# A change to a kernel

A Trainium2 kernel in raw Bass. Each change is traced through the code before it is run; then its result is given, and at the end why.

## The inputs

From the reference program:

~~~python
kernel_name = 'mk_decoder_preln_d1_seqx_r8_6f096d'
~~~

The reference program's inputs, by name, type and shape:

~~~text
x: float32 [4, 256, 256]
ctx_1024: float32 [4, 256, 128]
L0_attn_attn_norm_w: float32 [256]
L0_attn_ffn_norm_w: float32 [256]
L0_attn_qkv_w: float32 [768, 256]
L0_attn_o_w: float32 [256, 256]
L0_attn_ffn_up_w: float32 [1024, 256]
L0_attn_ffn_down_w: float32 [256, 512]
L0_xattn_Wq: float32 [128, 128]
L0_xattn_bq: float32 [128]
L0_xattn_Wk: float32 [128, 128]
L0_xattn_bk: float32 [128]
L0_ffn_w_gate: float32 [1024, 256]
L0_ffn_w_up: float32 [1024, 256]
L0_ffn_w_down: float32 [256, 1024]
~~~

## The kernel

This version passes the check below. Parts that the changes do not touch are left out, as marked.

~~~python
from contextlib import ExitStack
import numpy as np
import concourse.bass as bass
from concourse import mybir
F32 = mybir.dt.float32
BF16 = mybir.dt.bfloat16
I16 = mybir.dt.int16
ALU = mybir.AluOpType
ACT = mybir.ActivationFunctionType
AX = mybir.AxisListType
P = 128
B, S, H = 4, 256, 256
CTX = 128
TOK = B * S
TILES = TOK // P
HC = H // P
NH, HD, BT = 16, 16, 32
JB = P // BT
HALF = P // 2
ROPE = 4 * HD // 2
# ... lines 21 to 23 left out
FC = FF // P
# ... lines 25 to 30 left out
MASKED = -1e30
TERNARY = [("qkv", HC, 3 * H), ("o", HC, H), ("down", IC, H), ("gate", HC, FF), ("up", HC, FF), ("down2", FC, H)]
STAGE_SLOTS = 2
STAGE_COLS = 2048
R = 2
VR = 3
VW = 4
PIECES = 4
STAGES = {
# ... lines 40 to 45 left out
    "project_qkv": ("pe", 0.65, ["z_turned"], []),
    "rope": ("dve", 1.33, ["project_qkv"], [("rope_add", R)]),
    "v_out": ("act", 0.35, ["project_qkv"], [("v_write", VW)]),
    "rope_add": ("pool", 1.38, ["rope"], [("turn_qk", R)]),
# ... lines 50 to 59 stand in the diff
    "p_turned": ("act", 0.46, ["turn_p"], [("apply_p", R)]),
    "apply_p": ("pe", 0.55, ["p_turned", "spread_v"], []),
    "context": ("dve", 1.47, ["apply_p"], [("turn_c", R)]),
    "quant_c": ("act", 0.37, ["context"], []),
    "scale_c": ("pool", 0.24, ["context"], []),
# ... lines 65 to 67 left out
    "add_o": ("dve", 0.39, ["project_o", "scale_c", "centre1"], []),
    "square": ("act", 0.38, ["add_o"], []),
    "rstd2": ("pool", 1.5, ["square"], []),
    "turn_h": ("pe", 0.22, ["add_o"], []),
# ... lines 72 to 116 left out
    "butterfly": ("pool", 2.48, ["half_paired"], [("turn_q_1", R), ("turn_q_0", R)]),
# ... lines 118 to 122 left out
    "turn_q_1": ("pe", 0.2, ["quant_q_1"], []),
    "q_turned_0": ("act", 0.46, ["turn_q_0"], [("ffn_down2", R)]),
    "q_turned_1": ("act", 0.46, ["turn_q_1"], [("ffn_down2", R)]),
    "ffn_down2": ("pe", 0.87, ["q_turned_0", "q_turned_1"], []),
    "add_out": ("dve", 0.39, ["ffn_down2", "scale_q"], []),
    "store": ("sp", 0.7, ["add_out"], []),
}
FIRST_NEEDS = {"project_qkv": [("qkv_clip", 0), ("qkv_clip", 1)],
               "scale_c": [("weight_scale", 1)], "scale_a": [("weight_scale", 2)],
               "scale_f": [("weight_scale", 4)], "scale_q": [("weight_scale", 5)],
# ... lines 133 to 139 stand in the diff
EMPTIED_BY = {"turn_" + n: [n + "_turned"] for n in ("att", "z", "qk", "p", "c", "h", "a", "xln", "f")}
EMPTIED_BY |= {f"turn_q_{i}": [f"q_turned_{i}"] for i in range(2)}
EMPTIED_BY |= {"turn_x3": ["x3_paired"], "project_qkv": ["rope", "v_out"], "scores": ["shift", "shift"], "apply_p": ["context"], "project_o": ["add_o"],
               "ffn_gate": ["silu"], "ffn_value": ["gated"], "ffn_down": ["add_down"], "mix": ["add_mix"],
               "rotate": ["quant_f"],
               "gate_0": ["silu2_0"], "gate_1": ["silu2_1"], "up_0": ["gated2_0"], "up_1": ["up_copied"],
               "turn_u_0": ["u_copied"], "turn_u_1": ["u_paired"],
               "hadamard_0": ["half_copied"], "hadamard_1": ["half_paired"], "ffn_down2": ["add_out"],
               "weight_sum": ["weight_scale"], "context_qk": ["context_bias", "context_bias"],
               "energy": ["energy_sum"]}
LAST_EMPTIES = {readers[k]: (name, k) for name, readers in EMPTIED_BY.items() for k in range(len(readers))
                if readers[k] not in ("context", "gated", "weight_scale", "context_bias",
                                      "energy_sum")}
GROUPS = [(0, 1), (1, 4), (4, TILES)]
def group_of(t):
    return next(i for i, (first, after_last) in enumerate(GROUPS) if t < after_last)
TILE_RANK = [0, -30.75, 85.75, 67.25, -36.75, 71.25, 85.75, 54.75]
WEIGHT_RANK = [-4.5, 289.5, 5.5, 405, 133.5, 270]
CONTEXT_RANK = 14.5
# ... lines 159 to 165 stand in the diff
          "square3": -5.5, "rstd3": -2.5, "turn_xln": 19.5, "xln_turned": -20.5, "add_mix": 2,
          "turn_x3": -14, "x3_copied": 5.5, "x3_paired": -23.5, "rotate": -7, "square4": 2, "rstd4": -1.5,
          "largest_f": 9.5, "quant_f": 16.5, "scale_f": -10.5, "turn_f": 2.5, "gate_0": -33.5, "up_0": 215.5,
          "gate_1": -12.5, "up_1": -6.5, "silu2_0": 2, "silu2_1": 0.5, "gated2_0": 9.5, "up_copied": 2.5,
          "gated2_1": 1.5, "turn_u_0": -1, "turn_u_1": 9, "u_copied": -3, "u_paired": -1, "hadamard_0": -34,
          "hadamard_1": 22, "half_copied": 2.5, "half_paired": -35.5, "butterfly": 27.5, "largest_q": 3.5,
          "quant_q_0": 0.5, "quant_q_1": 27, "turn_q_0": -7.5, "turn_q_1": -22, "q_turned_1": 2,
          "ffn_down2": 413, "add_out": 23.5, "store": 11.5, "norm1": -20.5, "scale1": -0.5, "scale_z": -0.5}
FOLD_RANK = -25.5
SINGLE_RANK = {("stats1", 0): 41, ("stats1", 1): -1, ("stats1", 2): 35, ("stats1", 3): -3.5,
# ... lines 176 to 186 left out
               ("project_qkv", 7): -30, ("rope", 0): 129.5, ("rope", 2): -36, ("rope", 3): 18.5,
               ("rope", 4): 32.5, ("rope", 5): 25, ("rope", 6): -4, ("rope", 7): -0.5, ("v_out", 0): -6,
# ... lines 189 to 191 left out
               ("rope_add", 7): -90, ("v_write", 1): -101, ("v_write", 2): -3, ("v_write", 3): 6,
               ("v_write", 4): 3, ("v_write", 5): 110, ("v_write", 6): -20.5, ("v_write", 7): -17,
               ("spread_v", 1): 11.5, ("spread_v", 2): -54.5, ("spread_v", 3): -7.5, ("spread_v", 4): 7,
               ("spread_v", 5): -52, ("spread_v", 6): 45.5, ("spread_v", 7): -0.5, ("turn_qk", 1): -101.5,
# ... lines 196 to 204 stand in the diff
               ("exp", 2): -50, ("exp", 3): 0.5, ("exp", 4): -34, ("exp", 5): 1.5, ("exp", 7): 51,
               ("turn_p", 0): -50, ("turn_p", 1): 10.5, ("turn_p", 2): 33, ("turn_p", 3): 7,
               ("turn_p", 4): -57.5, ("turn_p", 6): 24.5, ("turn_p", 7): 14, ("p_turned", 0): -23,
               ("p_turned", 1): 68.5, ("p_turned", 2): 15, ("p_turned", 3): 7, ("p_turned", 4): 50.5,
               ("p_turned", 5): 45, ("p_turned", 6): -1.5, ("p_turned", 7): 65, ("apply_p", 0): -63,
               ("apply_p", 1): -10, ("apply_p", 2): -1.5, ("apply_p", 3): 8.5, ("apply_p", 4): -4.5,
               ("apply_p", 6): -2.5, ("apply_p", 7): 102.5, ("context", 0): -1, ("context", 1): -158,
               ("context", 2): -82, ("context", 3): -123, ("context", 5): 31, ("context", 6): -1,
               ("context", 7): -19.5, ("quant_c", 0): -12.5, ("quant_c", 1): -9, ("quant_c", 2): -67,
# ... lines 214 to 221 left out
               ("add_o", 0): 39, ("add_o", 1): -2, ("add_o", 3): 11.5, ("add_o", 4): -27, ("add_o", 5): -20,
               ("add_o", 6): -38, ("add_o", 7): 83, ("square", 0): 36, ("square", 3): -26, ("square", 4): -4.5,
# ... lines 224 to 314 left out
               ("turn_q_0", 6): 82, ("turn_q_0", 7): -19, ("turn_q_1", 1): -30.5, ("turn_q_1", 2): 4,
               ("turn_q_1", 3): -15, ("turn_q_1", 4): -70, ("turn_q_1", 5): -36.5, ("turn_q_1", 6): 11.5,
               ("turn_q_1", 7): -30.5, ("q_turned_0", 0): -0.5, ("q_turned_0", 1): 6, ("q_turned_0", 2): 3.5,
# ... lines 318 to 321 left out
               ("ffn_down2", 3): -19, ("ffn_down2", 4): -120, ("ffn_down2", 5): -34, ("ffn_down2", 6): 40.5,
               ("ffn_down2", 7): -14.5, ("add_out", 0): -0.5, ("add_out", 1): 5.5, ("add_out", 2): 6,
               ("add_out", 3): -41.5, ("add_out", 4): 2, ("add_out", 5): -74.5, ("add_out", 6): -15.5,
               ("add_out", 7): 29, ("store", 1): 1, ("store", 2): 91, ("store", 3): 54, ("store", 4): -29.5,
# ... lines 326 to 332 stand in the diff
               ("weight_out", 0): -26, ("weight_abs", 2): -48, ("weight_sum", 2): 17,
               ("weight_scale", 2): -147.5, ("weight_round", 1): -72, ("weight_out", 1): -53.5,
               ("weight_abs", 3): 48.5, ("weight_sum", 3): -3, ("weight_scale", 3): 2.5,
# ... lines 336 to 351 left out
               ("turn_att", 7): -82, ("att_turned", 7): -50}
TABLE_LOAD = 1.3
TABLE_RANK = 613.0
# ... lines 355 to 361 stand in the diff
def graph():
    nodes = {}
    for k, (name, (engine, cost, needs, readers)) in enumerate(STAGES.items()):
        if name in EMPTIED_BY:
# ... lines 366 to 372 stand in the diff
    for t in range(TILES):
        i = group_of(t)
        nodes["stats1", t][2].append(("loaded", f"tokens{i}"))
        nodes["centre1", t][2].append(("rstd1", i))
        nodes["quant_z", t][2].append(("scale1", i))
        nodes["rope", t][2].append(("scale_z", i))
        nodes["v_out", t][2].append(("scale_z", i))
        nodes["mix", t][2].extend(("att_turned", 2 * (t // 2) + i) for i in range(2))
    for i, (first, after_last) in enumerate(GROUPS):
# ... lines 382 to 386 left out
                              rank + URGENT.get("scale1", 0))
        nodes["scale_z", i] = ("pool", 0.26, [("scale1", i), ("weight_scale", 0)],
                               rank + URGENT.get("scale_z", 0))
    last = TILES - 1
# ... lines 391 to 401 stand in the diff
    for c in range(HC):
        nodes["qkv_round", c] = ("dve", 0.45, [("weight_scale", 0)], WEIGHT_RANK[0])
# ... lines 404 to 410 stand in the diff
        nodes["weight_abs", i] = ("act", 0.22 + (0.83 * n if i else 0.65), free, rank)
        nodes["weight_sum", i] = ("pe", 0.2, [("weight_abs", i)] + ([] if i else [("qkv_abs", 0)]), rank)
        nodes["weight_scale", i] = ("dve", 0.33, [("weight_sum", i)], rank)
# ... lines 414 to 416 left out
    for i in range(2):
        nodes["context_qk", i] = ("pe", 2.1, [("loaded", "context")], CONTEXT_RANK)
# ... lines 419 to 429 left out
        engine, cost, after, rank = nodes[node]
        nodes[node] = (engine, cost, after, rank + earlier)
    return nodes
def plan():
    nodes = graph()
# ... lines 435 to 439 left out
    waiting = {e: {name: 0 for name, _ in nodes if nodes[name, 0][0] == e} for e in order}
    table = None
    now = 0.0
    while any(waiting.values()):
        for e in order:
# ... lines 445 to 447 left out
            for node in waiting[e].items():
                _, _, after, rank = nodes[node]
# ... lines 450 to 479 left out
def build(nc, x_in, qkv_w, o_w, down_w, gate_w, upper_w, down2_w, first_in, context_in, rope_in, mask_in, up_in,
          had_in, v_scratch, x_out):
    with ExitStack() as stack:
        def sb(name, shape, dt=F32):
            return stack.enter_context(nc.sbuf_tensor(name, shape, dt))
        def sem(name):
            return stack.enter_context(nc.semaphore(name))
        first = sb("first", [P, H + P + P // 2 + NH // 4])
        norm1w, ident, own_head = first[:, 0:H], first[:, H:H + P], first[:, H + P + P // 2:]
# ... lines 489 to 493 left out
        mask = sb("mask", [P, NH // 2 * BT], BF16)
        up_tables = sb("up_tables", [P, HC + HC * 2 * INTER])
        norm2w, upw = up_tables[:, 0:HC], up_tables[:, HC:].rearrange("p (c m) -> p c m", c=HC)
        had_tables = sb("had_tables", [P, P + HC * P])
        had, had256 = had_tables[:, 0:P], had_tables[:, P:].rearrange("p (c m) -> p c m", c=HC)
# ... lines 499 to 501 left out
        wv = [w[:, :].rearrange("p (c m) -> p c m", c=c) for w, (_, c, m) in zip(ternary, TERNARY)]
# ... lines 503 to 508 left out
        attT = sb("attT", [P, B, HC, S])
        attm = sb("attm", [P, 3, 2 * B])
        xs = sb("xs", [P, TILES, H])
        xhat = sb("xhat", [P, TILES, H])
        z = sb("z", [P, TILES, H])
        zT = sb("zT", [P, TILES, HC, P], BF16)
        rc = sb("rc", [P, R, 2 * H])
        rs = sb("rs", [P, R, 2 * H])
# ... lines 517 to 523 stand in the diff
        ctx = sb("ctx", [P, R, H])
        cT = sb("cT", [P, R, HC, P], BF16)
        junk = sb("junk", [P, H], BF16)
        junk3 = sb("junk3", [P, H], BF16)
        junk4 = sb("junk4", [P, H], BF16)
        hT = sb("hT", [P, R, HC, P])
        ga = sb("ga", [P, R, INTER])
        aT = sb("aT", [P, R, IC, P], BF16)
        xT = sb("xT", [P, R, HC, P])
        xc = sb("xc", [P, R, P])
        x4T = sb("x4T", [P, R, HC, P])
        fq = sb("fq", [P, R, H])
        fT = sb("fT", [P, R, HC, P], BF16)
# ... lines 537 to 543 left out
        bn = sb("bn", [P, TILES, 6])
        mv = sb("mv", [P, TILES, 2])
        sc = sb("sc", [P, TILES, 48])
        heads = sb("heads", [P, R, 2, NH])
        banks = stack.enter_context(nc.psum_tensor("banks", [P, BANKS, 512], F32))
        x_loaded = [sem(f"x_loaded{t}") for t in range(len(GROUPS))]
        weight_loaded = [sem(f"weight_loaded{i}") for i in range(len(TERNARY))]
        first_loaded, context_loaded, rope_loaded = sem("first_loaded"), sem("context_loaded"), sem("rope_loaded")
# ... lines 552 to 558 stand in the diff
        names += ["norm1", "rstd1", "scale1", "scale_z", "turn_att"]
        done = {n: sem("done_" + n) for n in names}
        weight_added, weight_total, weight_scaled = sem("weight_added"), sem("weight_total"), sem("weight_scaled")
        weight_rounded, weight_integer = sem("weight_rounded"), sem("weight_integer")
        context_product = sem("context_product")
        energy_ready, energy_largest = sem("energy_ready"), sem("energy_largest")
# ... lines 565 to 571 stand in the diff
        def qkv_chunk(buffer, c):
            return buffer[:, c * qkv_part:(c + 1) * qkv_part]
        def raw_weight(i):
            _, c, m = TERNARY[i]
            if i in (3, 4):
                late = uT[:, :, :, :].rearrange("p r c m -> p (r c m)") if i == 3 else gu[:, :, :].rearrange("p r f -> p (r f)")
# ... lines 578 to 585 stand in the diff
            return banks[:, TAKEN[name, t, k][0], :]
        def half_scores(t, r):
            return place("scores", t, r)[:, 0:2 * P]
        def free_of(name, t, k=0):
            i, before = TAKEN[name, t, k]
            return bank_free[i], before
        def ended(stage, t):
            if stage not in LAST_EMPTIES:
                return done[stage], t + 1
            name, k = LAST_EMPTIES[stage]
            free, before = free_of(name, t, k)
            return free, before + 1
        block = stack.enter_context(nc.Block())
        @block.sync
        def _(sp):
            def load(dst, src, s):
                sp.dma_start(dst, src).then_inc(s, 16)
            def load_weight(i, src):
                load(raw_weight(i).rearrange("p (c m) -> p c m", c=TERNARY[i][1]), src.rearrange("(c p) m -> p c m", p=P),
                     weight_loaded[i])
            def load_tokens(first, last):
                load(xs[:, first:last, :], x_in[first * P:last * P, :].rearrange("(t p) m -> p t m", p=P),
# ... lines 608 to 619 left out
            def fetch(i):
                w = 3 + i // PIECES
                if w == 5:
                    sp.wait_ge(qkv_integer, HC)
                src = (gate_w, upper_w, down2_w)[w - 3].rearrange("(c p) m -> p c m", p=P)
                per = TERNARY[w][1] * TERNARY[w][2] // PIECES
                first_of = i % PIECES * per
# ... lines 627 to 630 left out
                sp.dma_start(dst[:, c:c + n, cols], src[:, c:c + n, cols]).then_inc(weight_loaded[w], 16)
            def v_write(t):
                sp.wait_ge(*ended("v_out", t))
                if t == 0:
                    sp.wait_ge(vs_set, 1)
                sp.dma_start(v_scratch[t * P:(t + 1) * P, :],
                             vs[:, t % VW].rearrange("p h g d -> p (h g d)")).then_inc(v_written[t % VW], 16)
# ... lines 638 to 644 stand in the diff
                for h4 in range(4):
# ... lines 646 to 666 stand in the diff
        @block.gpsimd
        def _(pool):
            steps = [0]
            def step(ins):
                steps[0] += 1
                ins.then_inc(pool_step, 1)
                pool.wait_ge(pool_step, steps[0])
            g = nc.gpsimd
            g.memset(ones[:, :], 1.0).then_inc(consts_set, 1)
            g.memset(vs[:, :, :, :, HD:HD + 1], 1.0).then_inc(vs_set, 1)
# ... lines 677 to 684 stand in the diff
                half, both, tmp = (sc[:, first:after_last, k] for k in (40, 3, 42))
                step(g.tensor_scalar(tmp, mv[:, first:after_last, 1], 1.0 + EPS, EPS * EPS, ALU.mult, ALU.add))
                g.tensor_tensor(both, tmp, half, ALU.pow).then_inc(done["norm1"], 1)
            def rstd1(i):
                first, after_last = GROUPS[i]
                half, rstd, shift, tmp = (sc[:, first:after_last, k] for k in (40, 0, 12, 43))
                step(g.tensor_scalar(tmp, mv[:, first:after_last, 1], EPS, 1.0, ALU.add, ALU.mult))
                step(g.tensor_tensor(rstd, tmp, half, ALU.pow))
                step(g.tensor_tensor(shift, mv[:, first:after_last, 0], rstd, ALU.mult))
                g.tensor_scalar(shift, shift, -1.0, 1.0, ALU.mult, ALU.mult).then_inc(done["rstd1"], 1)
            def scale_z(i):
# ... lines 696 to 699 left out
                g.tensor_scalar(sc[:, first:after_last, 6], sc[:, first:after_last, 20], wscale[:, 0:1], 1.0 / QMAX,
                                ALU.mult, ALU.mult).then_inc(done["scale_z"], 1)
# ... lines 702 to 707 left out
            def energy_norm(i):
                free, before = free_of("energy", i)
                pool.wait_ge(free, before + 1)
                g.tensor_scalar(att[:, i % 2, :], att[:, i % 2, :], attm[:, 2, i:i + 1], -1.0 / S,
                                ALU.mult, ALU.add).then_inc(attention_ready, 1)
            def fold(_):
                pool.wait_ge(up_loaded, 16)
                for c in range(HC):
                    last = g.tensor_scalar(upw[:, c, :], upw[:, c, :], norm2w[:, c:c + 1], 1.0, ALU.mult, ALU.mult)
                    last.then_inc(up_ready, 1)
# ... lines 718 to 729 left out
            def dequant(t, at, out, w, stage, unit=1.0):
                pool.wait_ge(*ended(stage, t))
# ... lines 732 to 735 left out
            def scale_c(t):
                dequant(t, 22, 7, 1, "context").then_inc(done["scale_c"], 1)
# ... lines 738 to 744 left out
            def gated2_1(t):
                pool.wait_ge(*ended("silu2_1", t))
                pool.wait_ge(*ended("up_copied", t))
                u = gu[:, t % R, 512:]
                g.tensor_tensor(u, u, upc[:, t % R, :], ALU.mult).then_inc(done["gated2_1"], 1)
            def butterfly(t):
                if t == TILES - 1:
                    pool.wait_ge(last_half_summed, 1)
                else:
                    pool.wait_ge(*ended("half_paired", t))
                if t == TILES - 1:
                    pool.wait_ge(done["turn_z"], FF // H)
                elif t >= R:
                    pool.wait_ge(done["turn_q_0"], t - R + 1)
                    pool.wait_ge(done["turn_q_1"], t - R + 1)
# ... lines 760 to 764 left out
            def rope_add(t):
                pool.wait_ge(*ended("rope", t))
                if t >= R:
                    pool.wait_ge(done["turn_qk"], t - R + 1)
# ... lines 769 to 786 left out
            run = {"weight_round": weight_round, "scale_z": scale_z, "scale_c": scale_c,
# ... lines 788 to 794 left out
        def _(act):
# ... lines 796 to 804 left out
            def weight_abs(i):
                _, c, m = TERNARY[i]
                n = c * m if i else m
                act.wait_ge(weight_loaded[i], 16 if i < 3 else 16 * PIECES)
# ... lines 809 to 819 left out
            def context_bias(i):
                act.wait_ge(context_product, i + 1)
                for k in range(2):
                    a.activation(qkx[:, i, k * 512:(k + 1) * 512], place("context_qk", i, k), ACT.Identity,
                                 bias=bqk[:, i:i + 1]).then_inc(free_of("context_qk", i, k)[0], 1)
# ... lines 825 to 830 left out
            def att_turned(i):
                turned("att", i, attT[:, i // 2, :, (i % 2) * P:(i % 2 + 1) * P], None)
            def turned(name, t, out, before, integers=False):
                made = "turn_" + name
                act.wait_ge(done[made], t + 1)
                if before and t >= R:
                    act.wait_ge(done[before], t - R + 1)
                if integers:
                    src = place(made, t).bitcast(I16)[:, 0:out.shape[1] * P].rearrange("p (c m) -> p c m", m=P)
                    ins = a.activation(out, src, ACT.Copy, bias=-float(WORD))
                else:
                    src = place(made, t)[:, 0:out.shape[1] * P].rearrange("p (c m) -> p c m", m=P)
                    ins = a.copy(out, src)
                ins.then_inc(free_of(made, t)[0], 1)
            def z_turned(t):
                turned("z", t, zT[:, t], None, True)
            def v_out(t):
                act.wait_ge(done["project_qkv"], t + 1)
                act.wait_ge(done["scale_z"], group_of(t) + 1)
                if t >= VW:
                    act.wait_ge(v_written[t % VW], 16 * (t // VW))
                a.activation(vs[:, t % VW, :, :, 0:HD],
# ... lines 853 to 861 stand in the diff
                a.activation(p, p, ACT.Exp, scale=HD ** -0.5).then_inc(done["exp"], 1)
            def p_turned(t):
                turned("p", t, pT[:, t % R], "apply_p")
            def c_turned(t):
                turned("c", t, cT[:, t % R], "project_o", True)
            def square(t):
                act.wait_ge(*ended("add_o", t))
# ... lines 869 to 871 left out
            def square3(t):
                act.wait_ge(*ended("add_down", t))
                if t:
                    act.wait_ge(done["square3"], t)
                a.activation(junk3[:, :], xs[:, t, :], ACT.Square, scale=-float(H), bias=sc[:, t, 13:14],
                             accum_out=sc[:, t, 15:16]).then_inc(done["square3"], 1)
            def square4(t):
                act.wait_ge(done["rotate"], t + 1)
                if t:
                    act.wait_ge(done["square4"], t)
                a.activation(junk4[:, :], place("rotate", t)[:, 0:H], ACT.Square,
# ... lines 883 to 885 left out
            def silu(t):
# ... lines 887 to 890 left out
                a.activation(ga[:, t % R, :], place("ffn_gate", t), ACT.Silu,
                             scale=sc[:, t, 4:5]).then_inc(free_of("ffn_gate", t)[0], 1)
# ... lines 893 to 896 left out
            def quant_c(t):
                quantise(t, 22, ctx[:, t % R, :], "context").then_inc(done["quant_c"], 1)
            def quant_f(t):
                if t >= R:
                    act.wait_ge(done["turn_f"], t - R + 1)
                quantise(t, 26, place("rotate", t)[:, 0:H], "largest_f",
                         fq[:, t % R, :]).then_inc(free_of("rotate", t)[0], 1)
# ... lines 904 to 913 left out
            def x3_copied(t):
                act.wait_ge(done["turn_x3"], t + 1)
                if t >= R:
                    act.wait_ge(*ended("x3_paired", t - R))
                a.copy(xc[:, t % R, :], place("turn_x3", t)[:, 0:P]).then_inc(done["x3_copied"], 1)
            def f_turned(t):
                turned("f", t, fT[:, t % R], "up_1", True)
            def silu2(t, n):
# ... lines 922 to 925 left out
                a.activation(gu[:, t % R, 512 * n:512 * (n + 1)], place(f"gate_{n}", t), ACT.Silu,
                             scale=sc[:, t, 10:11]).then_inc(free_of(f"gate_{n}", t)[0], 1)
            def up_copied(t):
# ... lines 929 to 931 left out
                a.activation(upc[:, t % R, :], place("up_1", t), ACT.Copy,
                             scale=sc[:, t, 11:12]).then_inc(free_of("up_1", t)[0], 1)
            def copied(made, t, out, before):
                act.wait_ge(done[made], t + 1)
                if t >= R:
                    act.wait_ge(*ended(before, t - R))
                a.copy(out, place(made, t)).then_inc(free_of(made, t)[0], 1)
# ... lines 939 to 946 left out
            run = {"weight_abs": weight_abs, "weight_out": weight_out, "qkv_out": qkv_out,
# ... lines 948 to 959 left out
        def _(pe):
# ... lines 961 to 966 left out
            def turn_tile(name, t, src, chunks, after):
                pe.wait_ge(*ended(after, t))
                out = claim(name, t)
                for c in range(chunks):
                    last = nc.tensor.transpose(out[:, c * P:(c + 1) * P], src[:, c * P:(c + 1) * P], ident)
                last.then_inc(done[name], 1)
            def turn_integers(name, t, src, chunks, after):
                pe.wait_ge(*ended(after, t))
                out = claim(name, t).bitcast(BF16)
                words = src.bitcast(BF16).rearrange("p (m two) -> p two m", two=2)[:, 0]
                for c in range(chunks):
                    last = nc.tensor.transpose(out[:, c * P:(c + 1) * P], words[:, c * P:(c + 1) * P], identb)
                last.then_inc(done[name], 1)
            def product(out, left, right, chunks):
                for c in range(chunks):
                    last = m(out, left[:, c, :], right[:, c, :], start=(c == 0), stop=(c == chunks - 1))
# ... lines 983 to 990 left out
            def context_qk(i):
                pe.wait_ge(context_loaded, 16)
                for n in range(2):
                    last = m(claim("context_qk", i, n), wqkT[:, i * CTX:(i + 1) * CTX],
                             ctxT[:, n * 512:(n + 1) * 512], start=True, stop=True)
                last.then_inc(context_product, 1)
# ... lines 997 to 1005 left out
            def turn_att(i):
                pe.wait_ge(attention_ready, i + 1)
                out = claim("turn_att", i)
                for c in range(HC):
                    last = nc.tensor.transpose(out[:, c * P:(c + 1) * P], att[:, i % 2, c * P:(c + 1) * P], ident)
                last.then_inc(done["turn_att"], 1)
            def turn_z(t):
                if t == 0:
                    pe.wait_ge(first_loaded, 16)
                turn_integers("turn_z", t, z[:, t, :], HC, "quant_z")
            def project_qkv(t):
                pe.wait_ge(*ended("z_turned", t))
                if t == 0:
                    pe.wait_ge(qkv_ready, HC)
                left = zT[:, t]
                product(claim("project_qkv", t, 0), left, w_qkv[:, :, 0:2 * H], HC)
                product(claim("project_qkv", t, 1)[:, 0:H], left, w_qkv[:, :, 2 * H:3 * H],
                        HC).then_inc(done["project_qkv"], 1)
            def turn_qk(t):
                turn_tile("turn_qk", t, rot[:, t % R, :], 4, "rope_add")
# ... lines 1026 to 1035 stand in the diff
                for r, j in parts:
                    m(half_scores(t, r)[BT * j:BT * (j + 1), :], identb[HALF * r:HALF * (r + 1), HALF * r:HALF * r + BT],
                      mask[HALF * r:HALF * (r + 1), :], start=True, stop=False, skip_group_check=True,
                      tile_position=(HALF * r, BT * j))
# ... lines 1040 to 1046 stand in the diff
            def turn_p(t):
                turn_tile("turn_p", t, pr[:, t % R].rearrange("p h k -> p (h k)"), 4, "exp")
            def apply_p(t):
                pe.wait_ge(*ended("p_turned", t))
                pe.wait_ge(v_spread[t % VR], 64 * (t // VR + 1))
                out = claim("apply_p", t)
                W = HD + 1
                for g in range(4):
                    by_half = 2 * (g % 2) + g // 2
                    for j in range(JB):
                        last = m(out[BT * j:BT * (j + 1), 4 * W * g:4 * W * (g + 1)],
                                 pT[:, t % R, by_half, BT * j:BT * (j + 1)], vd[:, t % VR, j, :, W * g:W * (g + 1)],
                                 start=True, stop=True, tile_position=(0, BT * j))
                last.then_inc(done["apply_p"], 1)
            def turn_c(t):
                turn_integers("turn_c", t, ctx[:, t % R, :], HC, "quant_c")
            def project_o(t):
                pe.wait_ge(*ended("c_turned", t))
                if t == 0:
                    pe.wait_ge(weight_integer, 1)
                product(claim("project_o", t)[:, 0:H], cT[:, t % R], w_o, HC).then_inc(done["project_o"], 1)
            def turn_h(t):
                turn_tile("turn_h", t, xhat[:, t, :], HC, "add_o")
            def ffn_up(name, t, n):
                pe.wait_ge(*ended("h_turned", t))
                if t == 0:
                    pe.wait_ge(up_ready, HC)
                product(claim(name, t), hT[:, t % R], upw[:, :, n * INTER:(n + 1) * INTER], HC).then_inc(done[name], 1)
            def turn_a(t):
                turn_integers("turn_a", t, ga[:, t % R, :], IC, "quant_a")
            def ffn_down(t):
                pe.wait_ge(*ended("a_turned", t))
# ... lines 1079 to 1083 left out
            def mix(t):
                b = t // HC
                pe.wait_ge(*ended("xln_turned", t))
                for i in (2 * b, 2 * b + 1):
                    pe.wait_ge(*ended("att_turned", i))
                product(claim("mix", t)[:, 0:H], xT[:, t % R], attT[:, b], HC).then_inc(done["mix"], 1)
            def turn_x3(t):
                turn_tile("turn_x3", t, xs[:, t, :], HC, "add_mix")
            def rotate(t):
                pe.wait_ge(*ended("x3_paired", t))
# ... lines 1094 to 1096 left out
                for c in range(HC):
                    last = m(out[:, c * P:(c + 1) * P], x4T[:, t % R, c, :], had256[:, c, :], start=True, stop=True)
                last.then_inc(done["rotate"], 1)
            def turn_f(t):
                turn_integers("turn_f", t, fq[:, t % R, :], HC, "quant_f")
            def gate_up(name, t, weights, n):
                pe.wait_ge(*ended("f_turned", t))
                if t == 0:
                    pe.wait_ge(weight_integer, 4)
                product(claim(name, t), fT[:, t % R], weights[:, :, 512 * n:512 * (n + 1)],
                        HC).then_inc(done[name], 1)
            def turn_u(t, n):
                turn_tile(f"turn_u_{n}", t, gu[:, t % R, 512 * n:512 * (n + 1)], 4, f"gated2_{n}")
            def hadamard(t, n):
                pe.wait_ge(*ended("u_paired", t))
                out = claim(f"hadamard_{n}", t)
                for c, chunk in enumerate((2 * n, 2 * n + 1, 2 * n + 4, 2 * n + 5)):
                    last = m(out[:, c * P:(c + 1) * P], uT[:, t % R, chunk, :], had, start=True, stop=True)
                last.then_inc(done[f"hadamard_{n}"], 1)
            def turn_q(t, n):
                turn_integers(f"turn_q_{n}", t, rotated(t)[:, 512 * n:512 * (n + 1)], 4, f"quant_q_{n}")
            def ffn_down2(t):
                pe.wait_ge(*ended("q_turned_0", t))
# ... lines 1120 to 1122 left out
                for c in range(FC):
                    if c == FC // 2:
                        pe.wait_ge(*ended("q_turned_1", t))
                    by_bits = 4 * (c // 2 % 2) + 2 * (c // 4) + c % 2
                    last = m(out, qT[:, t % R, c, :], w_down2[:, by_bits, :], start=(c == 0), stop=(c == FC - 1))
                last.then_inc(done["ffn_down2"], 1)
            run = {"weight_sum": weight_sum, "context_qk": context_qk, "energy": energy, "turn_att": turn_att,
# ... lines 1130 to 1141 left out
            pe.wait_ge(consts_set, 1)
# ... lines 1143 to 1147 left out
        def _(dve):
# ... lines 1149 to 1154 left out
            def empties(name, t, ins, k=0):
                ins.then_inc(free_of(name, t, k)[0], 1)
# ... lines 1157 to 1160 left out
            def weight_scale(i):
                _, c, m = TERNARY[i]
# ... lines 1163 to 1171 left out
            def qkv_round(c):
                raw = qkv_chunk(staging[:, 0], c)
                v.tensor_scalar(raw, raw, winv[:, 0:1], ROUND, ALU.mult, ALU.add).then_inc(qkv_rounded, 1)
# ... lines 1175 to 1208 left out
            def scale1(i):
# ... lines 1210 to 1213 left out
                step(v.tensor_tensor(largest, largest, both, ALU.mult))
                step(v.tensor_scalar(largest, largest, QMIN, None, ALU.max))
                step(v.reciprocal(inverse, largest))
                v.scalar_tensor_tensor(inverse, inverse, QMAX, both, ALU.mult, ALU.mult).then_inc(done["scale1"], 1)
            def rope(t):
                qk = place("project_qkv", t, 0).rearrange("p (g d) -> p g d", d=ROPE)
                dve.wait_ge(done["project_qkv"], t + 1)
                dve.wait_ge(done["scale_z"], group_of(t) + 1)
# ... lines 1222 to 1224 left out
                    dve.wait_ge(done["rope_add"], t - R + 1)
                def times(out, table):
                    return v.scalar_tensor_tensor(out[:, t % R, :].rearrange("p (g d) -> p g d", d=ROPE), qk,
                                                  sc[:, t, 6:7], table[:, t % 2, :].unsqueeze(1).broadcast_to(
# ... lines 1229 to 1239 stand in the diff
                    dve.wait_ge(done["turn_p"], t - R + 1)
                s = [half_scores(t, r).rearrange("p (h k) -> p h k", k=BT) for r in range(2)]
                largest = heads[:, t % R, 0, :].rearrange("p (r h) -> p r h", r=2)
                out = pr[:, t % R].rearrange("p (r h) k -> p r h k", r=2)
# ... lines 1244 to 1246 left out
                for r in range(2):
                    dve.wait_ge(dve_step, steps[0] - 1 + r)
                    empties("scores", t, v.tensor_tensor(out[:, r], s[r],
                                                           largest[:, r].unsqueeze(2).broadcast_to([P, NH // 2, BT]),
                                                           ALU.subtract), r)
            def context(t):
# ... lines 1253 to 1256 left out
                sums = place("apply_p", t)[:, 0:NH * (HD + 1)].rearrange("p (h d) -> p h d", d=HD + 1)
# ... lines 1258 to 1261 left out
                quant_scale(t, 22, c).then_inc(done["context"], 1)
            def add_o(t):
# ... lines 1264 to 1267 left out
            def gated(t):
                dve.wait_ge(*ended("silu", t))
# ... lines 1270 to 1285 left out
            def largest_f(t):
                dve.wait_ge(done["rotate"], t + 1)
                dve.wait_ge(done["rstd4"], t + 1)
                factored_quant_scale(t, 26, place("rotate", t)[:, 0:H], 2, 2).then_inc(done["largest_f"], 1)
            def gated2_0(t):
                dve.wait_ge(*ended("silu2_0", t))
# ... lines 1292 to 1298 left out
            def x3_paired(t):
                dve.wait_ge(done["x3_copied"], t + 1)
                if t >= R:
                    dve.wait_ge(done["rotate"], t - R + 1)
# ... lines 1303 to 1305 left out
            def u_paired(t):
                dve.wait_ge(*ended("u_copied", t))
# ... lines 1308 to 1311 left out
            def half_paired(t):
                dve.wait_ge(*ended("half_copied", t))
# ... lines 1314 to 1322 left out
                copy, product = hc[:, t % R, :], place("hadamard_1", t)
                v.tensor_tensor(ha[:, t % R, 0:FF // 2], copy, product, ALU.add).then_inc(last_half_summed, 1)
# ... lines 1325 to 1334 left out
            def last_q_turned_1(t):
                dve.wait_ge(done["turn_q_1"], t + 1)
                dve.wait_ge(done["ffn_down2"], t - R + 1)
                src = place("turn_q_1", t).bitcast(I16)[:, 0:4 * P].rearrange("p (c m) -> p c m", m=P)
                empties("turn_q_1", t, v.tensor_scalar(qT[:, t % R, 4:8, :], src, -float(WORD), None, ALU.add))
            def add_out(t):
                if t == TILES - 2:
                    last_q_turned_1(TILES - 1)
                dve.wait_ge(done["ffn_down2"], t + 1)
                dve.wait_ge(done["scale_q"], t + 1)
                empties("ffn_down2", t, v.scalar_tensor_tensor(
                    xs[:, t, :], place("ffn_down2", t)[:, 0:H], sc[:, t, 9:10], xs[:, t, :], ALU.mult, ALU.add))
# ... lines 1347 to 1353 stand in the diff
            for name, t in ORDER["dve"]:
                run[name](t)
def layouts(x, ctx_1024, L0_attn_attn_norm_w, L0_attn_ffn_norm_w, L0_attn_qkv_w, L0_attn_o_w, L0_attn_ffn_up_w,
            L0_attn_ffn_down_w, L0_xattn_Wq, L0_xattn_bq, L0_xattn_Wk, L0_xattn_bk, L0_ffn_w_gate, L0_ffn_w_up,
            L0_ffn_w_down):
    qk = L0_attn_qkv_w[:2 * H].reshape(2, NH // 4, 4, 2, HD // 2, H).transpose(3, 0, 1, 4, 2, 5).reshape(2 * H, H)
    val = L0_attn_qkv_w[2 * H:].reshape(NH // 4, 4, HD, H).transpose(1, 0, 2, 3).reshape(H, H)
    qkv = np.concatenate([qk, val]).T
# ... lines 1362 to 1367 left out
    later = np.arange(BT)[None, :] > (np.arange(P) % BT)[:, None]
    mask = np.tile(np.where(later, MASKED, 0.0), (1, NH // 2))
    had = np.ones((1, 1))
    sizes = {}
    while had.shape[0] < P:
        had = np.block([[had, had], [had, -had]])
        sizes[had.shape[0]] = had
# ... lines 1375 to 1392 left out
def kernel(**inputs):
# ... lines 1394 to 1397 left out
    for name, a in layouts(**{k: np.asarray(v) for k, v in inputs.items()}):
        a = np.ascontiguousarray(a)
        arrays[f"in_{name}"] = a
        args.append(nc.dram_tensor(f"in_{name}", a.shape, mybir.dt.from_np(a.dtype), kind="ExternalInput").ap())
# ... lines 1402 to 1406 left out
~~~

## The check

Each version is built for the chip and then run in the instruction-level simulator with its race detector on. The run must end, and the outputs must be finite and agree with the reference within bounds. A version can fail by a data race, a semaphore race, a deadlock, NaN or inf, wrong values, a read of memory that it has not written, or a refusal by the build. The simulator fills memory that was never written with NaN and refuses most reads of bytes that still belong to an earlier tile. The race detector takes semaphore waits and drains, with what follows from them, as order. Queue order serves between TensorE's matmuls and transposes, except in the row-tile case below; on another engine it does not order a compute instruction's write after an earlier compute instruction's read, whatever the distance. It also counts as data races, when nothing orders them, two engines on one PSUM bank and 32-partition quadrant, reads included; two matmuls from different row tiles of one tiling mode into one bank and quadrant; and two Pool instructions in which different Q7 cores both read or both write the same 16 partitions, the cores being counted from each operand's start partition. A wait on an engine's compute instruction covers its earlier compute instructions. Most reads of SBUF or PSUM bytes last written under another tensor's name are refused, padding included.

## Change 1, to the kernel above

~~~diff
--- before.py
+++ after.py
@@ -50,10 +50,8 @@
     "v_write": ("sp", 0.8, ["v_out"], []),
     "spread_v": ("sp", 2.4, ["v_write"], [("apply_p", VR)]),
     "turn_qk": ("pe", 0.44, ["rope_add"], []),
-    "qk_turned": ("act", 0.46, ["turn_qk"], [("scores", R), ("spread_k", R)]),
-    "mask_k": ("dve", 1.8, ["qk_turned"], []),
-    "spread_k": ("sp", 2.65, ["qk_turned"], [("scores", R)]),
-    "scores": ("pe", 0.58, ["spread_k"], []),
+    "qk_turned": ("act", 1.5, ["turn_qk"], [("scores", R)]),
+    "scores": ("pe", 0.58, ["qk_turned"], []),
     "shift": ("dve", 1.33, ["scores"], [("turn_p", R)]),
     "exp": ("act", 0.5, ["shift"], []),
     "turn_p": ("pe", 0.44, ["exp"], []),
@@ -133,7 +131,7 @@
                "project_o": [("weight_out", 0)], "ffn_down": [("weight_out", 1)],
                "gate_0": [("weight_out", 3)], "ffn_down2": [("weight_out", 4)], "ffn_gate": [("fold", 0)],
                "weigh1": [("loaded", "first")], "turn_z": [("loaded", "first")], "rope": [("loaded", "rope")],
-               "scores": [("loaded", "mask"), ("mask_k", 0)], "spread_v": [("clear", 0)], "rotate": [("loaded", "had")],
+               "scores": [("loaded", "mask")], "spread_v": [("clear", 0)], "rotate": [("loaded", "had")],
                "half_paired": [("weight_out", 4)]}
 WARM_UP = 14
 BANKS = 8
@@ -159,7 +157,7 @@
 ENERGY_RANK = [-28, -16.5, -2, 5, -12.5, 7.5, 9, -48]
 URGENT = {"stats1": 63.5, "weigh1": 87.5, "centre1": 39.5, "quant_z": -5.5, "turn_z": -1.5,
           "z_turned": -14.5, "project_qkv": 41, "rope": 1.5, "v_out": -0.5, "rope_add": 1.5, "v_write": -6,
-          "spread_v": 23.5, "mask_k": -5, "spread_k": 4.5, "scores": 71.5, "exp": 21, "turn_p": 1.5,
+          "spread_v": 23.5, "scores": 71.5, "exp": 21, "turn_p": 1.5,
           "p_turned": 157, "apply_p": 10, "quant_c": -1.5, "turn_c": 0.5, "project_o": -133, "square": -12,
           "rstd2": 8, "turn_h": -9.5, "h_turned": -7.5, "ffn_gate": 201.5, "ffn_value": 166.5, "silu": -6,
           "quant_a": -1.5, "scale_a": 60, "turn_a": -0.5, "a_turned": -47, "ffn_down": -17.5,
@@ -196,9 +194,8 @@
                ("turn_qk", 2): 29, ("turn_qk", 3): 1, ("turn_qk", 4): 93, ("turn_qk", 5): -4,
                ("turn_qk", 6): -137, ("turn_qk", 7): 1.5, ("qk_turned", 0): -38, ("qk_turned", 1): 14,
                ("qk_turned", 2): 0.5, ("qk_turned", 3): 84.5, ("qk_turned", 4): -48.5, ("qk_turned", 5): 19.5,
-               ("qk_turned", 6): 118, ("qk_turned", 7): 37.5, ("mask_k", 0): -3, ("spread_k", 0): -78,
-               ("spread_k", 1): -23, ("spread_k", 2): -12, ("spread_k", 3): -63.5, ("spread_k", 4): -4,
-               ("spread_k", 5): -98, ("spread_k", 6): 6.5, ("spread_k", 7): -42.5, ("scores", 0): -57.5,
+               ("qk_turned", 6): 118, ("qk_turned", 7): 37.5,
+               ("scores", 0): -57.5,
                ("scores", 1): 32.5, ("scores", 2): 2.5, ("scores", 3): 57, ("scores", 4): 44.5,
                ("shift", 0): -2, ("shift", 1): 60.5, ("shift", 2): -0.5, ("shift", 3): -109.5,
                ("shift", 5): 3.5, ("shift", 6): 1, ("shift", 7): -5.5, ("exp", 0): -93, ("exp", 1): -45.5,
@@ -326,7 +323,7 @@
                ("store", 5): 8, ("store", 6): -23, ("norm1", 0): 26.5, ("rstd1", 0): 7.5, ("scale1", 0): 37.5,
                ("scale_z", 0): -36.5, ("norm1", 1): -62, ("rstd1", 1): -10.5, ("scale1", 1): -79,
                ("scale_z", 1): 15.5, ("norm1", 2): 28, ("rstd1", 2): -139, ("scale1", 2): 14.5,
-               ("scale_z", 2): -68.5, ("clear", 0): 25.5, ("clear", 2): 15.5, ("clear", 3): -11,
+               ("scale_z", 2): -68.5, ("clear", 0): 25.5, ("clear", 2): 15.5,
                ("fold", 0): -42.5, ("qkv_abs", 0): 68, ("qkv_round", 0): 1, ("qkv_clip", 0): 54,
                ("qkv_out", 1): -58.5, ("qkv_clip", 1): -55.5, ("weight_scale", 0): 53.5,
                ("weight_abs", 1): 165.5, ("weight_sum", 1): -1, ("weight_round", 0): -51.5,
@@ -355,7 +352,7 @@
 def table_of(name):
     return "exp" if name in ("exp", "energy_exp") else "silu" if name.startswith("silu") else None
 LATENCY = {"fetch": 2.8, "sp": 2.2, "act": 0.17, "pe": 0.24, "dve": 0.13, "pool": 0.12}
-CLEAR_RANK = [4.5, 23, 0, 0]
+CLEAR_RANK = [4.5, 23, 0]
 FREE_AT = {"pool": 1.0, "dve": 1.5, "pe": 5.5, "act": 3.0}
 LOADED = {"tokens0": 3.0, "weight_qkv": 4.2, "qkv_rest": 5.9, "first": 5.4, "tokens1": 6.5, "rope": 7.5, "context": 8.8,
           "tokens2": 10.3, "weight_o": 11.2, "mask": 11.5, "weight_down": 13.2, "up": 16.0, "had": 16.6}
@@ -366,7 +363,7 @@
             last = set(EMPTIED_BY[name])
             readers = readers + [x for s in last.union(*(STAGES[l][2] for l in last)) - {name}
                                  if name in STAGES[s][2] or s in last for x in STAGES[s][3]]
-        for t in range(TILES) if name != "mask_k" else (0,):
+        for t in range(TILES):
             after = [(s, t) for s in needs] + [(s, t - n) for s, n in readers if t >= n]
             after += FIRST_NEEDS.get(name, []) if t == 0 else []
             nodes[name, t] = (engine, cost, after, TILE_RANK[t] + k + URGENT.get(name, 0))
@@ -391,11 +388,9 @@
     nodes["half_paired", last] = ("dve", 2.4) + nodes["half_paired", last][2:]
     nodes["butterfly", last] = ("pool", 0.1, [("half_paired", last)], nodes["butterfly", last][3])
     nodes["q_turned_1", last] = ("act", 0.01) + nodes["q_turned_1", last][2:]
-    nodes["spread_k", 0] = ("sp", 0.01, [("qk_turned", 0)], nodes["spread_k", 0][3])
-    nodes["spread_k", 1][2].append(("clear", 2))
     nodes["spread_v", 1][2].append(("clear", 1))
-    nodes["spread_v", 2][2].append(("clear", 3))
-    for i, spent in enumerate((0.95, 0.95, 0.95, 0.95)):
+    nodes["spread_v", 2][2].append(("clear", 2))
+    for i, spent in enumerate((0.95, 0.95, 0.95)):
         nodes["clear", i] = ("pool", spent, [], CLEAR_RANK[i])
     nodes["fold", 0] = ("pool", 2.25, [("loaded", "up")], FOLD_RANK)
     nodes["qkv_abs", 0] = ("dve", 0.85, [("loaded", "qkv_rest")], WEIGHT_RANK[0])
@@ -404,7 +399,7 @@
         nodes["qkv_out", c] = ("act", 0.70, [("qkv_round", c)], WEIGHT_RANK[0])
         nodes["qkv_clip", c] = ("dve", 0.30, [("qkv_out", c)], WEIGHT_RANK[0])
     for i in range(3 * PIECES):
-        nodes["fetch", i] = ("sp", 0.4, [("spread_k", 1 + i // 2)], WEIGHT_RANK[3 + i // PIECES])
+        nodes["fetch", i] = ("sp", 0.4, [("spread_v", i // 2)], WEIGHT_RANK[3 + i // PIECES])
     for i, (_, c, m) in enumerate(TERNARY):
         rank, n = WEIGHT_RANK[i], c * m / 1000
         free = [("loaded", f"weight_{TERNARY[i][0]}")] if i < 3 else [("fetch", PIECES * (i - 2) - 1)]
@@ -517,7 +512,7 @@
         rot = sb("rot", [P, R, 2 * H])
         vs = sb("vs", [P, VW, 4, NH // 4, HD + 1])
         vd = sb("vd", [P, VR, JB, 4, NH // 4 * (HD + 1)])
-        qkT = sb("qkT", [P, R, 4, P])
+        qhT = sb("qhT", [P, R, HC, P])
         kd = sb("kd", [P, R, HC, NH // 4, P])
         pr = sb("pr", [P, R, NH, BT])
         pT = sb("pT", [P, R, 4, P])
@@ -552,7 +547,7 @@
         mask_loaded, up_loaded, had_loaded = sem("mask_loaded"), sem("up_loaded"), sem("had_loaded")
         qkv_rest_loaded, qkv_rest_added, qkv_rounded = sem("qkv_rest_loaded"), sem("qkv_rest_added"), sem("qkv_rounded")
         qkv_integer, qkv_ready, up_ready = sem("qkv_integer"), sem("qkv_ready"), sem("up_ready")
-        consts_set, vs_set, cleared = sem("consts_set"), sem("vs_set"), [sem(f"cleared{i}") for i in range(4)]
+        consts_set, vs_set, cleared = sem("consts_set"), sem("vs_set"), [sem(f"cleared{i}") for i in range(VR)]
         bank_free = [sem(f"bank_free{i}") for i in range(BANKS)]
         dve_step, act_step, pool_step = sem("dve_step"), sem("act_step"), sem("pool_step")
         names = [n for n in STAGES if STAGES[n][0] != "sp" and n not in LAST_EMPTIES]
@@ -565,7 +560,6 @@
         energy_powers, attention_ready = sem("energy_powers"), sem("attention_ready")
         v_written = [sem(f"v_written{i}") for i in range(VW)]
         v_spread = [sem(f"v_spread{i}") for i in range(VR)]
-        k_spread = [sem(f"k_spread{i}") for i in range(R)]
         stored = sem("stored")
         last_half_summed = sem("last_half_summed")
         qkv_part = TERNARY[0][2]
@@ -578,8 +572,6 @@
                 return late[:, 0:c * m]
             at = TERNARY[1][1] * TERNARY[1][2] if i == 2 else 0
             return staging[:, 1 if i in (1, 2) else 0, at:at + c * m]
-        def k_count(t):
-            return 16 * NH // 4 * (t // R + (1 if t % R else 0))
         def rotated(t):
             return z[:, 0:FF // H, :].rearrange("p t h -> p (t h)") if t == TILES - 1 else hb[:, t % R, :]
         def place(name, t, k=0):
@@ -638,7 +630,7 @@
             def spread_v(t):
                 sp.wait_ge(v_written[t % VW], 16 * (t // VW + 1))
                 if t < VR:
-                    sp.wait_ge(cleared[(0, 1, 3)[t]], 1)
+                    sp.wait_ge(cleared[t], 1)
                 if t >= VR:
                     sp.wait_ge(done["apply_p"], t - VR + 1)
                 w = NH // 4 * (HD + 1)
@@ -646,21 +638,10 @@
                     sp.dma_start(vd[BT * h4:BT * (h4 + 1), t % VR, :, h4, :],
                                  v_scratch[t * P:(t + 1) * P, w * h4:w * (h4 + 1)].rearrange(
                                      "(j k) m -> k j m", j=JB)).then_inc(v_spread[t % VR], 16)
-            def spread_k(t):
-                if t == 0:
-                    return
-                sp.wait_ge(*ended("qk_turned", t))
-                if t == 1:
-                    sp.wait_ge(cleared[2], 1)
-                if t >= R:
-                    sp.wait_ge(done["scores"], t - R + 1)
-                for h in range(NH // 4):
-                    sp.dma_start(kd[h::NH // 4, t % R, :, h, :],
-                                 qkT[h::NH // 4, t % R, 2:4, :]).then_inc(k_spread[t % R], 16)
             def store(t):
                 sp.wait_ge(*ended("add_out", t))
                 sp.dma_start(x_out[t * P:(t + 1) * P, :], xs[:, t, :]).then_inc(stored, 16)
-            run = {"fetch": fetch, "v_write": v_write, "spread_v": spread_v, "spread_k": spread_k, "store": store}
+            run = {"fetch": fetch, "v_write": v_write, "spread_v": spread_v, "store": store}
             for name, t in ORDER["sp"]:
                 run[name](t)
             sp.wait_ge(stored, 16 * TILES)
@@ -677,8 +658,7 @@
             g.memset(sc[:, :, 40:41], -0.5).then_inc(consts_set, 1)
             pool.wait_ge(consts_set, 2)
             def clear(i):
-                out = kd[:, 1] if i == 2 else vd[:, (0, 1, None, 2)[i]]
-                g.memset(out, 0.0).then_inc(cleared[i], 1)
+                g.memset(vd[:, i], 0.0).then_inc(cleared[i], 1)
             def norm1(i):
                 first, after_last = GROUPS[i]
                 pool.wait_ge(done["stats1"], after_last)
@@ -853,9 +833,14 @@
                              place("project_qkv", t, 1)[:, 0:H].rearrange("p (h g d) -> p h g d", h=4, d=HD), ACT.Copy,
                              scale=sc[:, t, 6:7]).then_inc(free_of("project_qkv", t, 1)[0], 1)
             def qk_turned(t):
-                if t > R:
-                    act.wait_ge(k_spread[t % R], k_count(t - R))
-                turned("qk", t, qkT[:, t % R], "scores")
+                act.wait_ge(done["turn_qk"], t + 1)
+                if t >= R:
+                    act.wait_ge(done["scores"], t - R + 1)
+                src = place("turn_qk", t).rearrange("p (c m) -> p c m", m=P)
+                a.copy(qhT[:, t % R], src[:, 0:2, :])
+                for h in range(NH // 4):
+                    last = a.activation(kd[:, t % R, :, h, :], src[:, 2:4, :], ACT.Copy, scale=own_head[:, h:h + 1])
+                last.then_inc(free_of("turn_qk", t)[0], 1)
             def exp(t):
                 act.wait_ge(*ended("shift", t))
                 p = pr[:, t % R]
@@ -1026,10 +1011,7 @@
             def scores(t):
                 pe.wait_ge(*ended("qk_turned", t))
                 if t == 0:
-                    pe.wait_ge(done["mask_k"], NH // 4)
                     pe.wait_ge(mask_loaded, 16)
-                else:
-                    pe.wait_ge(k_spread[t % R], k_count(t))
                 claim("scores", t, 0)
                 claim("scores", t, 1)
                 parts = [(r, j) for j in range(JB) for r in range(2)]
@@ -1040,7 +1022,7 @@
                 for c in range(HC):
                     for r, j in parts:
                         last = m(half_scores(t, r)[BT * j:BT * (j + 1), c * P:(c + 1) * P],
-                                 qkT[HALF * r:HALF * (r + 1), t % R, c, BT * j:BT * (j + 1)],
+                                 qhT[HALF * r:HALF * (r + 1), t % R, c, BT * j:BT * (j + 1)],
                                  kd[HALF * r:HALF * (r + 1), t % R, c, :, BT * j:BT * (j + 1)], start=False,
                                  stop=(c == HC - 1), skip_group_check=True, tile_position=(HALF * r, BT * j))
                 last.then_inc(done["scores"], 1)
@@ -1229,11 +1211,6 @@
                                                       [P, NH, ROPE]), ALU.mult, ALU.mult)
                 times(rc, cos)
                 empties("project_qkv", t, times(rs, sin))
-            def mask_k(_):
-                dve.wait_ge(*ended("qk_turned", 0))
-                for h in range(NH // 4):
-                    v.tensor_scalar(kd[:, 0, :, h, :], qkT[:, 0, 2:4, :], own_head[:, h:h + 1], None,
-                                    ALU.mult).then_inc(done["mask_k"], 1)
             def shift(t):
                 dve.wait_ge(done["scores"], t + 1)
                 if t >= R:
@@ -1347,7 +1324,7 @@
             run = {"weight_scale": weight_scale, "qkv_abs": qkv_abs,
                    "qkv_round": qkv_round, "qkv_clip": qkv_clip, "weigh1": weigh1, "scale1": scale1,
                    "energy_max": energy_max, "energy_sum": energy_sum, "stats1": stats1,
-                   "rope": rope, "mask_k": mask_k, "shift": shift, "context": context, "add_o": add_o,
+                   "rope": rope, "shift": shift, "context": context, "add_o": add_o,
                    "gated": gated, "add_down": add_down, "add_mix": add_mix, "largest_f": largest_f,
                    "gated2_0": gated2_0,
                    "x3_paired": x3_paired, "u_paired": u_paired, "half_paired": half_paired, "largest_q": largest_q, "add_out": add_out}
~~~

### Trace

1. The hunks in order.
 - STAGES: `mask_k` and `spread_k` go; `qk_turned` costs 1.5 with one reader, `scores`; `scores` needs `qk_turned`.
 - FIRST_NEEDS: `mask_k` leaves `scores`.
 - URGENT and SINGLE_RANK: the ranks of `mask_k`, `spread_k` and `("clear", 3)` go. CLEAR_RANK has three entries.
 - graph(): the range special case goes; three clears; `fetch` hangs on `spread_v` i // 2.
 - Buffers: `qkT` [P,2,4,128] becomes `qhT` [P,2,2,128].
 - Semaphores: `cleared` has VR = 3; `k_spread` and `k_count` go.
 - SP: `spread_v` waits on `cleared[t]`; `spread_k` goes.
 - Pool: `clear(i)` zeroes `vd[:, i]`.
 - ACT: `qk_turned` is one copy and four masked activations into `kd`.
 - PE: `scores` loses two waits and reads `qhT`.
 - DVE: `mask_k` goes.

2. Graph. Does an entry still name a missing node? `nodes[node]` would fail for a rank without its node. The remaining `("clear", 0)` and `("clear", 2)` exist, since `enumerate((0.95, 0.95, 0.95))` makes 0, 1 and 2. `spread_v` 0, 1, 2 need clears 0, 1, 2. Fetch i runs 0..11, so it needs `spread_v` 0..5, and all exist. The printed uses of `mask_k` and `spread_k` are all deleted. `half_paired` and `store` are untouched.

3. Deadlock. Each real wait should have a graph edge. `qk_turned(t)` waits for `done["turn_qk"]` (need) and, at t >= 2, `done["scores"]` at t-1 (reader `("scores", R)` gives scores t-2, count t-1). `scores(t)` waits for `ended("qk_turned", t)`. For t = 0 it waits for the mask, which FIRST_NEEDS keeps. `spread_v` at t = 0, 1, 2 waits for clears that have edges. Orders drawn from one plan respect these edges, so no cycle is visible. `fetch` at w = 5 waits for `qkv_integer` reaching 2. Fetch 8 follows `spread_v` 4, which follows `project_qkv`, which needs both `qkv_clip` nodes.

4. ACT and the bank. `EMPTIED_BY["turn_qk"]` is `["qk_turned"]`, so `ended("qk_turned", t)` is `bank_free[i]` at before + 1. The new body increments it once, on the last activation (h = 3). The four earlier ACT instructions carry nothing. Is the PE's read of `qhT` ordered after the copy? A wait on an engine's compute instruction covers its earlier compute instructions, so the copy and h = 0..2 are covered. PE also reclaims the bank only after that increment, so no bank conflict arises between the ACT reads and a later PE write. The count per use is one, as with `turned`.

5. Reuse of slots. At t = 2, slot 0 of `qhT` and `kd` is rewritten after `done["scores"]` >= 1. Scores 0 increments on its last matmul, and matmuls finish in program order. At t = 7, slot 1: the wait is for 6, which is scores 5. At t = 0 and 1 nothing earlier uses the slots. The Pool clear of `kd[:, 1]` is gone, and so are the DMA writes, so ACT is the only writer of `kd`.

6. Is `kd` fully written? `kd` is [P, 2, 2, 4, 128]. For each h, `kd[:, t % R, :, h, :]` is [128, 2, 128], and h covers 0..3, so all 1024 elements of the slot on all 128 partitions are written. The absent clear is no longer needed: a partition of another head receives finite × 0. `src` is 512 fp32 of one bank viewed as [128, 4, 128]; `src[:, 2:4, :]` matches the output.

7. Values. The removed `mask_k` multiplied the same k chunks by `own_head[:, h:h + 1]`, and the removed DMA copied partitions `h::4` only. Both built the same tile in the passing version, so column h is one on p % 4 == h. The ACT computes func(scale·in); Copy with a per-partition fp32 scale is one of the operand forms in the Trainium skill's "ScalarE: Activation LUTs", where pointer scales are listed. The scale is SBUF [128, 1], the source is PSUM fp32 and the output SBUF fp32. `scores` reads `qhT` chunks c = 0, 1, which were `qkT` chunks 0, 1, and `kd` as before.

8. Who orders ACT's first read of `own_head`? It lies in `first`, loaded under `first_loaded`. `qk_turned` has no wait on that. PE waits in `turn_z(0)`: `pe.wait_ge(first_loaded, 16)`. `turn_z(0)` precedes `turn_qk(0)` through z_turned, project_qkv, rope and rope_add, and ACT waits for `done["turn_qk"]` >= 1, which PE raises after that wait. What follows from waits counts as order, so the read is after the load.

9. `spread_v` and clears. t = 0 waits for `cleared[0]` and writes `vd` slot 0; t = 1 takes slot 1; t = 2 takes slot 2. `clear(i)` zeroes slot i. At t = 3 the wait is `done["apply_p"]` >= 1 for slot 0, already cleared. Each `v_spread[s]` rises 64 per trip, and apply_p demands 64·(t // 3 + 1); the next trip starts only after apply_p passed, so increments do not mix. The list `cleared` has length 3 and indices 0..2.

10. Waits gone with the removed blocks. SP loses its waits on `qk_turned`, `cleared[2]` and `scores`. `store`, `v_write` and `spread_v` each print their own waits. Fetches now may start after `spread_v(0)`, hence after `v_out(0)`. Their targets are `uT`, `gu` and staging slot 0; the last waits for `qkv_integer`. Whether an earlier user shares `uT` or `gu` rests on lines left out (627 to 630, 537 to 543). DVE loses its wait on qk_turned 0; `shift` has `done["scores"]` and `done["turn_p"]`. `scores(0)` on the mask keeps `mask_loaded`, and on the identity constants the PE's `first_loaded` wait in `turn_z(0)`.

11. Space. `qkT` took 2·4·128·4 = 4096 bytes; `qhT` takes 2048. SBUF use shrinks, and there are fewer semaphores.

12. Weighing. No printed fault remains. The riskiest new access is ACT's read of `own_head` without its own load wait; `pe.wait_ge(first_loaded, 16)` in `turn_z`, carried by `done["turn_qk"]`, closes it. The other exposure, earlier fetches, has no printed conflict. The forecast is a pass.

Verdict before the run: it passes the check (chance of passing: 86 in 100).

### Result

The version deadlocked.

~~~text
DeadlockException: Deadlock detected!
simulate(): machine quiescent with 6 timeline(s) still parked — deadlock:
  Core 0: ACT waits for DVE, DVE waits for PE, PE waits for ACT.
  Core 0: ACT is stuck at I-1249 (Activation, kernel.py:880): done_largest_q (Sem186) is 7 and must be >= 8. DVE I-3633 (Reciprocal, kernel.py:1172) would add 1, but comes 13 instructions after I-3613, where DVE is stuck.
  Core 0: DVE is stuck at I-3613 (EventSemaphore, just before kernel.py:1316): done_turn_q_1 (Sem191) is 7 and must be >= 8. PE I-2833 (Matmult, kernel.py:963) would add 1, but comes 9 instructions after I-2823, where PE is stuck.
  Core 0: PE is stuck at I-2823 (EventSemaphore, just before kernel.py:963): done_quant_q_0 (Sem187) is 7 and must be >= 8. ACT I-1249 (Activation, kernel.py:880) would add 1, but ACT is stuck at it.
  Core 0: PL is stuck at I-568 (EventSemaphore, just before kernel.py:743): last_half_summed (Sem216) is 0 and must be >= 1. DVE I-3622 (TensorTensor, kernel.py:1301) would add 1, but comes 6 instructions after I-3613, where DVE is stuck.
  Core 0: SP is stuck at I-157 (DMACopy, kernel.py:643): bank_free3 (Sem129) is 32 and must be >= 33. DVE I-3617 (TensorScalarPtr, kernel.py:1322) would add 1, but comes 3 instructions after I-3613, where DVE is stuck.
~~~

## Trying a fix

ACT holds at `quant_q_0` for tile 7 until `done_largest_q` reaches 8. DVE would raise it, but is stuck 13 instructions earlier in `add_out(6)`: at `t == TILES - 2` that calls `last_q_turned_1(7)`, which waits for `done["turn_q_1"]` at 8. PE stands in `turn_q` for tile 7 on `done_quant_q_0`, which closes the cycle. Pool and SP only follow. `graph()` gives `add_out(6)` no edge to `turn_q_1(7)`, so only costs and ranks kept it behind `half_paired(7)` and `largest_q(7)`. Removing the k stages and changing `qk_turned` to 1.5 replans the order and exposes this. A repair can supply that edge. The reverse slip sits beside it: the plan lets ACT's placeholder `q_turned_1(7)` free the bank, though DVE does so inside `add_out(6)`. That node needs `add_out(6)`. Edges hold for any ranks; retuning a rank would not.

~~~diff
--- before.py
+++ after.py
@@ -389,4 +389,6 @@
     nodes["butterfly", last] = ("pool", 0.1, [("half_paired", last)], nodes["butterfly", last][3])
     nodes["q_turned_1", last] = ("act", 0.01) + nodes["q_turned_1", last][2:]
+    nodes["add_out", last - 1][2].append(("turn_q_1", last))
+    nodes["q_turned_1", last][2].append(("add_out", last - 1))
     nodes["spread_v", 1][2].append(("clear", 1))
     nodes["spread_v", 2][2].append(("clear", 2))
~~~

The plan must now place `add_out(6)` after `turn_q_1(7)`, hence after `largest_q(7)`, and `ffn_down2(7)` after the bank has really been emptied. No printed need leads from `turn_q_1(7)` back to `add_out(6)`, so the graph stays acyclic. The order and bank assignment shift again, and the bank of `ffn_down2(6)` is held longer. A race hidden behind the deadlock, such as one from the earlier fetches, remains possible, but nothing printed shows one. Chance of passing: 82 in 100.

The patched version passed the check.

The run confirms that the two edges together clear the deadlock and bring out no second fault; the patched version was not run on a chip. The first cures the cycle. The second mirrors the wait of `ffn_down2` for the bank that `add_out(6)` frees; how the plan frees it is likely, since lines 450 to 479 are left out. Lines 414 to 416 and 419 to 429 of `graph()` are left out too, so that they add no edge from `turn_q_1(7)` to `add_out(6)` is inferred from the deadlock. The planner loses freedom to place `add_out(6)` early, but the change stays whole.

## Why change 1 failed

A queue runs in order, so an engine that waits for work which itself needs a later entry of the same queue never gets on. The printed `add_out` shows the wait, and its needs, `["ffn_down2", "scale_q"]`, do not. Before the change only the planned order protected it. A chip would hang too: the Trainium skill's "Debugging Trainium Hangs" names an unsatisfiable set of semaphore waits as a cause (not run).

The trace in hindsight. Step 3 went wrong. It stated the right principle, "Each real wait should have a graph edge", applied it only to `qk_turned`, `scores`, `spread_v` and one `fetch`, and concluded that "Orders drawn from one plan respect these edges, so no cycle is visible." That assumed that every wait in unchanged stages had its edge.

Removing `mask_k` and `spread_k`, raising `qk_turned` from 0.46 to 1.5 and moving the `fetch` edges can reorder the plan for stages that the diff does not edit. The waits of all stages therefore needed comparing with the graph.

The printed adjustments for `last` reduce `q_turned_1` to cost 0.01 on ACT and give `add_out` of tile 6 nothing, although its body does that tile's work on DVE. The exact new order could not be computed from the printed part of `plan()`, but the wait was in view, and no printed line gave it an edge. Step 12's "No printed fault remains" was therefore false, and 86 was too high.

To carry over. When a change alters costs, ranks or nodes that a planner turns into queue orders, compare every wait in every stage body with the planner's edges, above all special cases in which one tile's stage does another tile's work, because a wait that no edge, path of edges or other order fixed by the planner or the code implies is safe only while the planned order happens to satisfy it.
